# A change to a kernel

A Trainium2 kernel in Tile for eight cores. Each change is traced through the code before it is run; then its result is given, and at the end why.

## The inputs

From the reference program:

~~~python
kernel_name = 'mk_xattn_ffn_d2_seqx_r8_83f753'
~~~

The reference program's inputs, by name, type and shape, before any split over the cores:

~~~text
x: bfloat16 [8, 128, 512]
ctx_4096: bfloat16 [8, 128, 512]
L0_xattn_Wq: bfloat16 [512, 512]
L0_xattn_bq: bfloat16 [512]
L0_xattn_Wk: bfloat16 [512, 128]
L0_xattn_bk: bfloat16 [128]
L0_xattn_Wv: bfloat16 [512, 128]
L0_xattn_bv: bfloat16 [128]
L0_xattn_Wo: bfloat16 [512, 512]
L0_xattn_bo: bfloat16 [512]
L0_ffn_gate_w: bfloat16 [16, 512]
L0_ffn_bias: bfloat16 [16]
L0_ffn_Wg: bfloat16 [16, 256, 512]
L0_ffn_Wu: bfloat16 [16, 256, 512]
L0_ffn_Wd: bfloat16 [16, 512, 256]
L0_ffn_Sg: bfloat16 [256, 512]
L0_ffn_Su: bfloat16 [256, 512]
L0_ffn_Sd: bfloat16 [512, 256]
L1_xattn_Wq: bfloat16 [512, 4096]
L1_xattn_Wk: bfloat16 [512, 512]
L1_xattn_Wv: bfloat16 [512, 512]
L1_xattn_Wo: bfloat16 [4096, 512]
L1_ffn_weight: bfloat16 [512, 512]
L1_ffn_lora_A: bfloat16 [8, 512, 16]
L1_ffn_lora_B: bfloat16 [8, 16, 512]
L1_ffn_gw1: bfloat16 [32, 512]
L1_ffn_gb1: bfloat16 [32]
L1_ffn_ln_gamma: bfloat16 [32]
L1_ffn_ln_beta: bfloat16 [32]
L1_ffn_gw2: bfloat16 [8, 32]
L1_ffn_gb2: bfloat16 [8]
~~~

## The kernel

This version passes the check below.

~~~python
import math
from concourse import mybir
from concourse.masks import make_identity
from concourse.kernels.custom_comms.mesh import tile_mesh_allgather_device, tile_mesh_alltoall_device
BF = mybir.dt.bfloat16
HF = mybir.dt.float16
F32 = mybir.dt.float32
ACT = mybir.ActivationFunctionType
ALU = mybir.AluOpType
AX = mybir.AxisListType
G8 = [list(range(8))]
ALLAX = ("core_a", "core_b", "hbm")
def input_shard_spec():
    return {
        "x": (ALLAX, None, None),
        "ctx_4096": (ALLAX, None, None),
        "L0_ffn_Wg": (ALLAX, None, None),
        "L0_ffn_Wu": (ALLAX, None, None),
        "L0_ffn_Wd": (ALLAX, None, None),
    }
def kernel(tc, ins, outs):
    nc = tc.nc
    out = outs[0]
    P = 128
    V, S, T, GP = nc.vector, nc.scalar, nc.tensor, nc.gpsimd
    with tc.tile_pool(name="w", bufs=1) as wp, tc.tile_pool(name="sb", bufs=1) as sb, \
            tc.tile_pool(name="wk", bufs=3) as wk, tc.psum_pool(name="ps", bufs=2) as ps:
        def load(name, shape, ap, dt=BF, tag=None, bufs=1):
            t = wp.tile(shape, dt, name=name, tag=tag or name, bufs=bufs)
            nc.sync.dma_start(out=t[:], in_=ap)
            return t
        def kview(ap):
            return ap.rearrange("(k p) n -> p k n", p=P)
        def bcast(name, ap, n):
            return load(name, [P, n], ap.rearrange("(o n) -> o n", o=1).to_broadcast([P, n]))
        x = load("x", [P, 512], ins["x"][0, :, :])
        ctx = load("ctx", [P, 512], ins["ctx_4096"][0, :, :])
        wq0 = sb.tile([P, 4, 512], BF, name="wq0", tag="s4a")
        nc.sync.dma_start(out=wq0[:], in_=kview(ins["L0_xattn_Wq"][:, :]))
        wk0 = load("wk0", [P, 4, 128], kview(ins["L0_xattn_Wk"][:, :]))
        bk = bcast("bk", ins["L0_xattn_bk"], 128)
        bq = bcast("bq", ins["L0_xattn_bq"], 512)
        wg_r = load("wg_r", [P, 4, 512], ins["L0_ffn_Wg"].rearrange("e (c p) h -> p (e c) h", p=P), tag="raw4", bufs=3)
        wu_r = load("wu_r", [P, 4, 512], ins["L0_ffn_Wu"].rearrange("e (c p) h -> p (e c) h", p=P), tag="raw4", bufs=3)
        wv0 = load("wv0", [P, 4, 128], kview(ins["L0_xattn_Wv"][:, :]))
        bv = bcast("bv", ins["L0_xattn_bv"], 128)
        wo0 = sb.tile([P, 4, 512], BF, name="wo0", tag="s4b")
        nc.sync.dma_start(out=wo0[:], in_=kview(ins["L0_xattn_Wo"][:, :]))
        bo = bcast("bo", ins["L0_xattn_bo"], 512)
        sg_r = load("sg_r", [P, 2, 512], kview(ins["L0_ffn_Sg"][:, :]))
        su_r = load("su_r", [P, 2, 512], kview(ins["L0_ffn_Su"][:, :]))
        sd_r = load("sd_r", [P, 4, 256], kview(ins["L0_ffn_Sd"][:, :]))
        gw_r = load("gw_r", [16, 512], ins["L0_ffn_gate_w"][:, :])
        gbias = bcast("gbias", ins["L0_ffn_bias"], 16)
        wd_r = load("wd_r", [P, 8, 256], ins["L0_ffn_Wd"].rearrange("e (c p) i -> p (e c) i", p=P), tag="raw4", bufs=3)
        wk1 = load("wk1", [P, 4, 512], kview(ins["L1_xattn_Wk"][:, :]))
        wv1 = load("wv1", [P, 4, 512], kview(ins["L1_xattn_Wv"][:, :]))
        gw1_r = load("gw1_r", [32, 512], ins["L1_ffn_gw1"][:, :])
        gw2_r = wp.tile([8, 33], BF, name="gw2_r")
        nc.sync.dma_start(out=gw2_r[:, 0:32], in_=ins["L1_ffn_gw2"][:, :])
        nc.sync.dma_start(out=gw2_r[:, 32:33], in_=ins["L1_ffn_gb2"].rearrange("(p o) -> p o", o=1))
        gb1 = bcast("gb1", ins["L1_ffn_gb1"], 32)
        lnp = wp.tile([32, 2], BF, name="lnp")
        nc.sync.dma_start(out=lnp[:, 0:1], in_=ins["L1_ffn_ln_gamma"].rearrange("(p o) -> p o", o=1))
        nc.sync.dma_start(out=lnp[:, 1:2], in_=ins["L1_ffn_ln_beta"].rearrange("(p o) -> p o", o=1))
        w1_r = load("w1_r", [P, 4, 512], kview(ins["L1_ffn_weight"][:, :]), tag="raw4", bufs=3)
        la = wp.tile([P, 4, 8, 16], BF, name="la")
        for k in range(4):
            nc.sync.dma_start(out=la[:, k], in_=ins["L1_ffn_lora_A"][:, k * P:(k + 1) * P, :].rearrange("e p r -> p e r"))
        lb = load("lb", [P, 512], ins["L1_ffn_lora_B"].rearrange("e r o -> (e r) o"))
        wq1 = wp.tile([P, 4, 4096], BF, name="wq1")
        wq1v = kview(ins["L1_xattn_Wq"][:, :])
        wo1 = wp.tile([P, 32, 512], BF, name="wo1")
        wo1v = kview(ins["L1_xattn_Wo"][:, :])
        ET = mybir.EngineType
        with tc.manual_schedule(engines={ET.PE, ET.Activation, ET.DVE}):
            ident = wp.tile([P, P], BF, name="ident")
            make_identity(nc, ident[:])
            identh = wp.tile([P, P], HF, name="identh")
            make_identity(nc, identh[:])
            ones = wp.tile([P, P], HF, name="ones")
            V.memset(ones[:], 1.0)
            mhalf = wp.tile([P, 1], F32, name="mhalf")
            V.memset(mhalf[:], -0.5)
            onesb = wp.tile([P, P], BF, name="onesb")
            V.memset(onesb[:], 1.0)
            def mmt():
                return ps.tile([P, 512], F32, tag="mm", name="mm", bufs=2)
            def bigt():
                return ps.tile([P, 2, 512], F32, tag="big", name="big", bufs=2)
            def trt(dt=BF, tag="tr"):
                return ps.tile([P, 8, P], dt, tag=tag, name="tr", bufs=2 if tag == "mm" else 1)
            def vcopy(o, i):
                V.tensor_copy(o, i)
            def scopy(o, i):
                S.copy(o, i)
            def transposes(pairs_in, dest, eng, tag="tr"):
                dt = pairs_in[0].dtype
                t = trt(dt, tag)
                n = len(pairs_in)
                rows = pairs_in[0].shape[0]
                for i, a in enumerate(pairs_in):
                    T.transpose(t[:, i, 0:rows], a, (ident if dt == BF else identh)[0:rows, 0:rows])
                eng(dest, t[:, 0:n, 0:rows])
            def rstd(chunks, st=None, n=2):
                if st is None:
                    n = len(chunks)
                    st = wk.tile([P, 2, 6], F32, tag="st", name="st")
                    for i, c in enumerate(chunks):
                        V.bn_stats(st[:, i, :], c)
                mv = wk.tile([P, 2], F32, tag="mv", name="mv")
                V.bn_aggr(mv[:], st[:, 0:n, :])
                rs = wk.tile([P, 1], F32, tag="rs", name="rs")
                V.tensor_scalar(mv[:, 1:2], mv[:, 1:2], 1e-5, None, ALU.add)
                GP.tensor_tensor(rs[:], mv[:, 1:2], mhalf[:], ALU.pow)
                return mv[:, 0:1], rs[:]
            def halves(t):
                return [t[:, 0:256], t[:, 256:512]]
            def ln_hi(src, chunks, name, st=None):
                m, r = rstd(chunks, st)
                t = sb.tile([P, 512], HF, name=name, tag="lnh")
                V.tensor_scalar(t[:], src, m, r, ALU.subtract, ALU.mult)
                return t, m, r
            def tr512(src, name, eng, ptag="tr", tag=None):
                d = sb.tile([P, 4, P], src.dtype, name=name, tag=tag or name)
                transposes([src[:, k * P:(k + 1) * P] for k in range(4)], d[:], eng, ptag)
                return d
            def warmup(n):
                b = bigt()
                for i in range(n):
                    T.matmul(b[:, 0, :], identh[:], xall[:, 0, :], start=True, stop=True)
            ctxT = tr512(ctx, "ctxT", scopy, "aux")
            xn, _, _ = ln_hi(x[:], [x[:]], "xn")
            kpad = sb.tile([P, 8, 32], HF, name="kpad")
            GP.memset(kpad[:], 0.0)
            GP.memset(kpad[:, :, 16:17], 1.0)
            qpad = [sb.tile([P, 4, 4, 32], HF, name=f"qpad{i}") for i in range(2)]
            for q in qpad:
                GP.memset(q[:], 0.0)
            vaug = sb.tile([P, 8, 17], HF, name="vaug")
            GP.memset(vaug[:, :, 16:17], 1.0)
            identf = wp.tile([P, P], F32, name="identf")
            make_identity(nc, identf[:])
            sel2 = wp.tile([2, 2, P], HF, name="sel2")
            GP.memset(sel2[:], 0.0)
            for e in range(2):
                GP.affine_select(out=sel2[:, e, :], in_=sel2[:, e, :], compare_op=ALU.not_equal, fill=1.0, base=-e,
                                 pattern=[[0, P]], channel_multiplier=1)
            xb = sb.tile([P, 512], F32, name="xb", tag="f2", bufs=2)
            GP.tensor_tensor(xb[:], x[:], bo[:], ALU.add)
            xT = tr512(xn, "xT", vcopy, tag="xT")
            tk = mmt()
            for k in range(4):
                T.matmul(tk[:, 0:128], ctxT[:, k, :], wk0[:, k, :], start=(k == 0), stop=(k == 3))
            V.tensor_tensor(kpad[:, :, 0:16], tk[:, 0:128].rearrange("p (h d) -> p h d", h=8),
                            bk[:].rearrange("p (h d) -> p h d", h=8), ALU.add)
            kT = sb.tile([P, 2, P], HF, name="kT")
            tq = [mmt(), None]
            for hh in range(2):
                if hh:
                    tq[1] = ps.tile([P, 512], F32, tag="aux", name="tq1", bufs=1)
                for k in range(4):
                    T.matmul(tq[hh][:, 0:256], xT[:, k, :], wq0[:, k, hh * 256:(hh + 1) * 256], start=(k == 0), stop=(k == 3))
                V.tensor_tensor(qpad[hh][:, :, :, 0:16], tq[hh][:, 0:256].rearrange("p (j g d) -> p g j d", j=4, g=4),
                                bq[:, hh * 256:(hh + 1) * 256].rearrange("p (j g d) -> p g j d", j=4, g=4), ALU.add)
                if not hh:
                    transposes([kpad[:, h2 * 4:(h2 + 1) * 4, :].rearrange("p a b -> p (a b)") for h2 in range(2)], kT[:], scopy)
            def qtrans(hh, name, eng, tag="tr"):
                qT = sb.tile([P, 4, P], HF, name=name, tag=name)
                transposes([qpad[hh][:, g].rearrange("p a b -> p (a b)") for g in range(4)], qT[:], eng, tag)
                return qT
            qT1 = [qtrans(0, "qT00", vcopy), None]
            qT1[1] = qtrans(1, "qT01", scopy, "aux")
            wgT = sb.tile([P, 4, 4, P], BF, name="wgT")
            wuT = sb.tile([P, 4, 4, P], BF, name="wuT")
            sgT = sb.tile([P, 2, 4, P], BF, name="sgT")
            suT = sb.tile([P, 2, 4, P], BF, name="suT")
            sdT = sb.tile([P, 2, 4, P], BF, name="sdT")
            wdT = sb.tile([P, 2, 2, 4, P], BF, name="wdT")
            gwT = sb.tile([P, 4, 16], F32, name="gwT")
            def wgu(r, d, ec, eng, tag="mm"):
                transposes([r[:, ec + a, k * P:(k + 1) * P] for a in range(2) for k in range(4)],
                           d[:, ec:ec + 2].rearrange("p a k i -> p (a k) i"), eng, tag)
            def wsd(r, d, eng, tag="mm"):
                transposes([r[:, hc, c * P:(c + 1) * P] for c in range(2) for hc in range(4)],
                           d.rearrange("p c h n -> p (c h) n"), eng, tag)
            mxs = [sb.tile([P, 4, 4], F32, name=f"mx{hh}") for hh in range(2)]
            def S0(hh, jp):
                b = bigt()
                for j2 in range(2):
                    hj = jp * 2 + j2
                    pr = slice(32 * hj, 32 * hj + 32)
                    for g in range(4):
                        T.matmul(b[:, j2, g * P:(g + 1) * P], qT1[hh][pr, g, :], kT[pr, hh, :], start=True, stop=True)
                V.tensor_reduce(mxs[hh][:, jp * 2:jp * 2 + 2, :], b[:].rearrange("p j (g k) -> p j g k", g=4), AX.X, ALU.max)
            def negmax(hh):
                V.tensor_scalar(qpad[hh][:, :, :, 16], mxs[hh][:].rearrange("p j g -> p g j"), -1.0, None, ALU.mult)
            pT0 = sb.tile([P, 8, 512], HF, name="pT0", tag="A8")
            def ST0(hh, jp, qT2):
                b = bigt()
                for j2 in range(2):
                    hj = jp * 2 + j2
                    pr = slice(32 * hj, 32 * hj + 32)
                    T.matmul(b[:, j2, :], kT[pr, hh, :], qT2[pr].rearrange("p a b -> p (a b)"), start=True, stop=True)
                h0 = hh * 4 + jp * 2
                S.activation(pT0[:, h0:h0 + 2, :], b[:], ACT.Exp, scale=0.25)
            S0(0, 0)
            S0(0, 1)
            wgu(wg_r, wgT, 0, scopy)
            wgu(wg_r, wgT, 2, scopy)
            S0(1, 0)
            negmax(0)
            t = ps.tile([P, 512], F32, tag="aux", name="tv", bufs=1)
            for k in range(4):
                T.matmul(t[:, 0:128], ctxT[:, k, :], wv0[:, k, :], start=(k == 0), stop=(k == 3))
            S0(1, 1)
            qT2a = qtrans(0, "qT00", scopy)
            V.tensor_tensor(vaug[:, :, 0:16], t[:, 0:128].rearrange("p (h d) -> p h d", h=8),
                            bv[:].rearrange("p (h d) -> p h d", h=8), ALU.add)
            negmax(1)
            ST0(0, 0, qT2a)
            qT2b = qtrans(1, "qT01", vcopy)
            wgu(wu_r, wuT, 0, vcopy)
            ST0(0, 1, qT2a)
            wgu(wu_r, wuT, 2, vcopy, "aux")
            ST0(1, 0, qT2b)
            wgu(sg_r, sgT, 0, vcopy)
            ST0(1, 1, qT2b)
            y0 = sb.tile([P, 512], HF, name="y0")
            y0T = sb.tile([P, 4, P], HF, name="y0T", tag="xT")
            def AV0(hh):
                t = mmt()
                for j in range(4):
                    for g in range(4):
                        i = j * 4 + g
                        T.matmul(t[:, i * 17:(i + 1) * 17], pT0[:, hh * 4 + j, g * P:(g + 1) * P], vaug[:, hh * 4 + j, :],
                                 start=True, stop=True)
                tv = t[:, 0:272].rearrange("p (i d) -> p i d", d=17)
                rc = wk.tile([P, 16], F32, tag="rc", name="rc")
                V.reciprocal(rc[:], tv[:, :, 16])
                V.tensor_tensor(y0[:, hh * 256:(hh + 1) * 256].rearrange("p (i d) -> p i d", d=16), tv[:, :, 0:16],
                                rc[:].unsqueeze(2).to_broadcast([P, 16, 16]), ALU.mult)
            def Y0(hh):
                transposes([y0[:, k * P:(k + 1) * P] for k in (2 * hh, 2 * hh + 1)], y0T[:, 2 * hh:2 * hh + 2, :], vcopy)
            AV0(0)
            wgu(su_r, suT, 0, vcopy, "aux")
            Y0(0)
            AV0(1)
            wsd(sd_r, sdT[:], scopy, "aux")
            Y0(1)
            t = mmt()
            for k in range(4):
                T.matmul(t[:], y0T[:, k, :], wo0[:, k, :], start=(k == 0), stop=(k == 3))
            x1 = sb.tile([P, 512], F32, name="x1", tag="f2", bufs=2)
            V.tensor_tensor(x1[:], t[:], xb[:], ALU.add)
            wsd(wd_r[:, 0:4], wdT[:, 0], scopy, "aux")
            transposes([gw_r[:, k * P:(k + 1) * P] for k in range(4)], gwT[:], scopy, "mm")
            wsd(wd_r[:, 4:8], wdT[:, 1], scopy, "aux")
            xh, m_, r_ = ln_hi(x1[:], [x1[:]], "x1n")
            xhT = tr512(xh, "xhT", scopy)
            xall = sb.tile([P, 8, 4 * P], HF, name="xall", tag="B8")
            tile_mesh_allgather_device(tc, xall[:], xhT[:].rearrange("p k t -> p (k t)"), "R p f -> S p R f", replica_groups=G8)
            xf = sb.tile([P, 512], F32, name="xf", tag="fa")
            V.tensor_scalar(xf[:], x1[:], m_, r_, ALU.subtract, ALU.mult)
            gb05 = sb.tile([P, 16], F32, name="gb05")
            V.tensor_scalar(gb05[:], gbias[:], 0.5, None, ALU.add)
            t = mmt()
            for k in range(4):
                T.transpose(t[:, k * P:(k + 1) * P], xf[:, k * P:(k + 1) * P], identf[:])
            xfT = sb.tile([P, 4, P], F32, name="xfT", tag="fb")
            S.copy(xfT[:], t[:].rearrange("p (k n) -> p k n", k=4))
            g_ = bigt()
            for i, w_ in ((0, sgT), (1, suT)):
                for c in range(2):
                    for k in range(4):
                        T.matmul(g_[:, i, c * P:(c + 1) * P], w_[:, c, k, :], xhT[:, k, :], start=(k == 0), stop=(k == 3))
                if i == 0:
                    t = mmt()
                    for k in range(4):
                        T.matmul(t[:, 0:16], xfT[:, k, :], gwT[:, k, :], start=(k == 0), stop=(k == 3))
            th = wk.tile([P, 16], F32, tag="th", name="th")
            S.activation(th[:], t[:, 0:16], ACT.Tanh, scale=0.5)
            sc = sb.tile([P, 16], F32, name="sc")
            V.scalar_tensor_tensor(sc[:], th[:], 0.5, gb05[:], ALU.mult, ALU.add)
            m8 = wk.tile([P, 8], F32, tag="m8", name="m8")
            V.max(m8[:], sc[:])
            msk = sb.tile([P, 16], F32, name="msk")
            V.scalar_tensor_tensor(msk[:], sc[:], m8[:, 3:4], sc[:], ALU.is_ge, ALU.mult)
            den = wk.tile([P, 2], F32, tag="den", name="den")
            V.tensor_reduce(den[:, 0:1], m8[:, 0:4], AX.X, ALU.add)
            V.tensor_scalar(den[:, 0:1], den[:, 0:1], 1e-20, None, ALU.add)
            V.reciprocal(den[:, 1:2], den[:, 0:1])
            cw = sb.tile([P, 16], HF, name="cw")
            V.tensor_scalar(cw[:], msk[:], den[:, 1:2], None, ALU.mult)
            kT1 = sb.tile([P, 4, 256], HF, name="kT1")
            v1 = sb.tile([P, 2, 512], HF, name="v1")
            def k1(srcT, c, eng):
                t = mmt()
                for j in range(4):
                    for k in range(4):
                        T.matmul(t[:, j * P:(j + 1) * P], wk1[:, k, j * P:(j + 1) * P], srcT[:, k, :],
                                 start=(k == 0), stop=(k == 3))
                eng(kT1[:, :, c * P:(c + 1) * P], t[:].rearrange("p (j n) -> p j n", j=4))
            def v1_(srcT, c, eng):
                t = mmt()
                for k in range(4):
                    T.matmul(t[:], srcT[:, k, :], wv1[:, k, :], start=(k == 0), stop=(k == 3))
                eng(v1[:, c, :], t[:])
            k1(ctxT, 0, scopy)
            tt = trt(HF)
            T.transpose(tt[0:16, 0, :], cw[:], identh[:])
            cwT = sb.tile([16, P], HF, name="cwT")
            V.tensor_copy(cwT[:], tt[0:16, 0, :])
            cwall = sb.tile([2, 8, P], HF, name="cwall")
            tile_mesh_alltoall_device(tc, cwall[:], cwT[:], "R (S e) t -> S e R t", sizes={"S": 8}, replica_groups=G8)
            GP.tensor_copy(wq1[0:2, 0, 0:4096:1024], cwall[0:2, 0, 0:4])
            for j in range(4):
                nc.sync.dma_start(out=wq1[:, :, j * 1024:(j + 1) * 1024], in_=wq1v[:, :, j * 1024:(j + 1) * 1024])
            sgl = wk.tile([P, 512], HF, tag="sgl", name="sgl", bufs=2)
            S.activation(sgl[:, 0:256], g_[:, 0, 0:256], ACT.Silu)
            zs = sb.tile([P, 2, P], HF, name="zs")
            V.tensor_tensor(zs[:].rearrange("p a b -> p (a b)"), sgl[:, 0:256], g_[:, 1, 0:256], ALU.mult)
            t = mmt()
            for c in range(2):
                T.matmul(t[:], zs[:, c, :], sdT[:, c].rearrange("p a b -> p (a b)"), start=(c == 0), stop=(c == 1))
            x1s = sb.tile([P, 512], F32, name="x1s", tag="f2", bufs=2)
            V.tensor_tensor(x1s[:], t[:], x1[:], ALU.add)
            cwb = sb.tile([P, 2, 1024], HF, name="cwb", tag="c4")
            zT = sb.tile([P, 4, 1024], HF, name="zT", tag="A8")
            obuf = [sb.tile([P, 8, 256], HF, name=f"obuf{i}", tag=("s4a", "s4b")[i]) for i in range(2)]
            xv = xall[:].rearrange("p r (k t) -> p r k t", k=4)
            zus = {}
            def GU(hf, ec):
                b = bigt()
                for w_, i in ((wgT, 0), (wuT, 1)):
                    for k in range(4):
                        T.matmul(b[:, i, :], w_[:, ec, k, :], xv[:, hf * 4:(hf + 1) * 4, k, :],
                                 start=(k == 0), stop=(k == 3))
                sgl = wk.tile([P, 512], HF, tag="sgl", name="sgl", bufs=2)
                S.activation(sgl[:], b[:, 0, :], ACT.Silu)
                zu = wk.tile([P, 512], HF, tag="zu", name="zu", bufs=3)
                V.tensor_tensor(zu[:], sgl[:], b[:, 1, :], ALU.mult)
                zus[hf, ec] = zu
            def Z(hf, ec):
                V.tensor_tensor(zT[:, ec, hf * 512:(hf + 1) * 512], zus[hf, ec][:], cwb[:, ec // 2, hf * 512:(hf + 1) * 512], ALU.mult)
            GU(0, 0)
            GU(0, 1)
            for h2 in range(2):
                for e in range(2):
                    t = mmt()
                    T.matmul(t[:], sel2[:, e, :], cwall[:, h2 * 4:(h2 + 1) * 4, :].rearrange("p a b -> p (a b)"),
                             start=True, stop=True)
                    scopy(cwb[:, e, h2 * 512:(h2 + 1) * 512], t[:])
            order = [(hf, ec) for hf in range(2) for ec in range(4)]
            for i in range(2, 8):
                GU(*order[i])
                Z(*order[i - 2])
            warm = wk.tile([P, 1], F32, tag="warm", name="warm")
            S.activation(warm[:], cwb[:, 0, 0:1], ACT.Exp, scale=0.0)
            Z(1, 2)
            Z(1, 3)
            oall = [sb.tile([P, 8, 256], HF, name=f"oall{i}") for i in range(2)]
            def down(half):
                for rp in range(4):
                    t = mmt()
                    for r in (2 * rp, 2 * rp + 1):
                        for ec in range(4):
                            T.matmul(t[:, (r % 2) * 256:(r % 2 + 1) * 256], zT[:, ec, r * P:(r + 1) * P],
                                     wdT[:, ec // 2, ec % 2, 2 * half:2 * half + 2].rearrange("p a b -> p (a b)"),
                                     start=(ec == 0), stop=(ec == 3))
                    (vcopy if rp % 2 else scopy)(obuf[half][:, 2 * rp:2 * rp + 2, :], t[:].rearrange("p (r n) -> p r n", r=2))
            down(0)
            down(1)
            with tc.collective(replica_groups=G8, shared_outs=[oall[0][:], oall[1][:]], sems=2) as cc:
                for half in range(2):
                    cc.remote_dma_broadcast_einops(oall[half][:], obuf[half][:], remote_sem=cc.sems[half],
                                                   rearrange="R P S F -> S P R F")
                for half in range(2):
                    cc.wait_inc(cc.sems[half], 16, acquire=[oall[half][:]])
            v1_(ctxT, 0, scopy)
            w1T = sb.tile([P, 4, 4, P], BF, name="w1T", tag="c4")
            for k in range(0, 4, 2):
                transposes([w1_r[:, oc, (k + a) * P:(k + a + 1) * P] for a in range(2) for oc in range(4)],
                           w1T[:, k:k + 2].rearrange("p a o n -> p (a o) n"), scopy, "aux")
            gw1T = sb.tile([P, 4, 32], F32, name="gw1T")
            gw1b = sb.tile([P, 4, 32], BF, name="gw1b")
            tt = trt(BF)
            for k in range(4):
                T.transpose(tt[:, k, 0:32], gw1_r[:, k * P:(k + 1) * P], ident[0:32, 0:32])
            T.transpose(tt[0:33, 4, 0:8], gw2_r[:], ident[0:8, 0:8])
            V.tensor_copy(gw1T[:], tt[:, 0:4, 0:32])
            V.tensor_copy(gw1b[:], tt[:, 0:4, 0:32])
            gw2T = sb.tile([33, 8], F32, name="gw2T")
            V.tensor_copy(gw2T[:], tt[0:33, 4, 0:8])
            t = mmt()
            for k in range(4):
                T.matmul(t[:, 0:32], onesb[:], gw1b[:, k, :], start=(k == 0), stop=(k == 3))
            ncs = sb.tile([P, 32], F32, name="ncs")
            V.tensor_scalar(ncs[:], t[:, 0:32], -1.0, None, ALU.mult)
            lnpf = sb.tile([32, 2], F32, name="lnpf")
            V.tensor_copy(lnpf[:], lnp[:])
            warmup(3)
            x2 = sb.tile([P, 512], F32, name="x2", tag="f2", bufs=2)
            st2 = wk.tile([P, 2, 6], F32, tag="st", name="st")
            for half in range(2):
                t = mmt()
                hs = slice(half * 256, half * 256 + 256)
                for r in range(8):
                    T.matmul(t[:, 0:256], identh[:], oall[half][:, r, :], start=(r == 0), stop=(r == 7))
                V.tensor_tensor(x2[:, hs], t[:, 0:256], x1s[:, hs], ALU.add)
                V.bn_stats(st2[:, half, :], x2[:, hs])
                if half == 0:
                    warmup(2)
            GP.tensor_copy(wo1[0:1, 0:32:8, 0], oall[1][0:1, 0, 0:4])
            for j in range(4):
                nc.sync.dma_start(out=wo1[:, j * 8:(j + 1) * 8, :], in_=wo1v[:, j * 8:(j + 1) * 8, :])
            warmup(8)
            xn2, _, _ = ln_hi(x2[:], None, "xn2", st2)
            x2T = tr512(xn2, "x2T", vcopy)
            sc1 = 1.0 / math.sqrt(128.0)
            oT = sb.tile([P, 32, P], HF, name="oT", tag="A8")
            qTs, prs, pTs = {}, {}, {}
            def QT(i):
                t = mmt()
                for h in range(4):
                    hd = i * 4 + h
                    for k in range(4):
                        T.matmul(t[:, h * P:(h + 1) * P], wq1[:, k, hd * P:(hd + 1) * P], x2T[:, k, :],
                                 start=(k == 0), stop=(k == 3))
                qTs[i] = wk.tile([P, 4, P], HF, tag="qTj", name="qTj", bufs=2)
                V.tensor_copy(qTs[i][:], t[:].rearrange("p (h t) -> p h t", h=4))
            def SM(i):
                j = i // 2
                b = bigt()
                bv_ = b[:].rearrange("p a (b n) -> p (a b) n", b=2)
                for h in range(4):
                    T.matmul(bv_[:, h, :], qTs[i][:, h, :], kT1[:, j, :], start=True, stop=True)
                mx1 = wk.tile([P, 4], F32, tag="mx1", name="mx1")
                V.tensor_reduce(mx1[:], bv_, AX.X, ALU.max)
                nm = wk.tile([P, 4], F32, tag="nm", name="nm")
                V.tensor_scalar(nm[:], mx1[:], -sc1, None, ALU.mult)
                pr = wk.tile([P, 4, 256], HF, tag="pr", name="pr", bufs=3)
                ls = wk.tile([P, 4], F32, tag="ls", name="ls")
                for h in range(4):
                    S.activation(pr[:, h, :], bv_[:, h, :], ACT.Exp, bias=nm[:, h:h + 1], scale=sc1, accum_out=ls[:, h:h + 1])
                prs[i] = pr, ls
            def NO(i):
                pr, ls = prs[i]
                rl = wk.tile([P, 4], F32, tag="rl", name="rl")
                V.reciprocal(rl[:], ls[:])
                GP.tensor_tensor(pr[:], pr[:], rl[:].unsqueeze(2).to_broadcast([P, 4, 256]), ALU.mult)
            def TR(i):
                pTs[i] = wk.tile([P, 4, 2, P], HF, tag="pTj", name="pTj", bufs=2)
                transposes([prs[i][0][:, h, c * P:(c + 1) * P] for h in range(4) for c in range(2)],
                           pTs[i][:].rearrange("p h c n -> p (h c) n"), scopy)
            def AV(i):
                j = i // 2
                t = mmt()
                for c in range(2):
                    T.matmul(t[:], v1[:, c, j * P:(j + 1) * P], pTs[i][:, :, c, :], start=(c == 0), stop=(c == 1))
                V.tensor_copy(oT[:, i * 4:i * 4 + 4, :], t[:].rearrange("p (h n) -> p h n", h=4))
            QT(0)
            k1(x2T, 1, vcopy)
            SM(0)
            QT(1)
            v1_(x2T, 1, scopy)
            for i in range(1, 8):
                SM(i)
                NO(i - 1)
                if i < 7:
                    QT(i + 1)
                if i >= 3:
                    AV(i - 3)
                if i >= 2:
                    TR(i - 2)
            NO(7)
            wo_ = [ps.tile([P, 512], F32, tag="aux", name="wo_", bufs=1), mmt()]
            def WO(h0, h1, half):
                hs = slice(half * 256, half * 256 + 256)
                for hd in range(h0, h1):
                    T.matmul(wo_[half][:, 0:256], oT[:, hd, :], wo1[:, hd, hs], start=(hd == 0), stop=(hd == 31))
            AV(5)
            WO(0, 24, 0)
            TR(6)
            AV(6)
            WO(0, 28, 1)
            TR(7)
            WO(24, 28, 0)
            AV(7)
            x3 = sb.tile([P, 512], F32, name="x3", tag="f2", bufs=2)
            for half in range(2):
                hs = slice(half * 256, half * 256 + 256)
                WO(28, 32, half)
                V.tensor_tensor(x3[:, hs], wo_[half][:, 0:256], x2[:, hs], ALU.add)
            x3T = sb.tile([P, 4, P], F32, name="x3T", tag="fb")
            for half in range(2):
                t = bigt()
                for k in range(2):
                    kk = half * 2 + k
                    T.transpose(t[:, 0, k * P:(k + 1) * P], x3[:, kk * P:(kk + 1) * P], identf[:])
                S.copy(x3T[:, half * 2:half * 2 + 2, :], t[:, 0, 0:256].rearrange("p (k n) -> p k n", k=2))
            th_ = mmt()
            for k in range(4):
                T.matmul(th_[:, 0:32], x3T[:, k, :], gw1T[:, k, :], start=(k == 0), stop=(k == 3))
            warmup(2)
            yh, m_, r_ = ln_hi(x3[:], halves(x3), "x3n")
            h0 = sb.tile([P, 32], F32, name="h0")
            V.scalar_tensor_tensor(h0[:], ncs[:], m_, th_[:, 0:32], ALU.mult, ALU.add)
            h1 = sb.tile([P, 32], F32, name="h1")
            V.scalar_tensor_tensor(h1[:], h0[:], r_, gb1[:], ALU.mult, ALU.add)
            st = wk.tile([P, 2, 6], F32, tag="st", name="st")
            V.bn_stats(st[:, 0, :], h1[:])
            yhT = tr512(yh, "yhT", scopy, tag="x2T")
            m, r = rstd(None, st, 1)
            V.tensor_scalar(h1[:], h1[:], m, r, ALU.subtract, ALU.mult)
            tA = mmt()
            for k in range(4):
                T.matmul(tA[:, 0:P], yhT[:, k, :], la[:, k].rearrange("p e r -> p (e r)"), start=(k == 0), stop=(k == 3))
            tmpA = sb.tile([P, P], F32, name="tmpA")
            S.copy(tmpA[:], tA[:, 0:P])
            o_ = bigt()
            def main(half):
                for k in range(4):
                    T.matmul(o_[:, half, 0:256], yhT[:, k, :], w1T[:, k, 2 * half:2 * half + 2].rearrange("p a b -> p (a b)"),
                             start=(k == 0), stop=False)
            main(0)
            t = mmt()
            T.transpose(t[0:32, 0:P], h1[:], identf[:])
            h1T = sb.tile([33, P], F32, name="h1T")
            GP.memset(h1T[32:33, :], 1.0)
            S.activation(h1T[0:32, :], t[0:32, 0:P], ACT.Relu, scale=lnpf[:, 0:1], bias=lnpf[:, 1:2])
            gt = mmt()
            T.matmul(gt[:, 0:8], h1T[:], gw2T[:], start=True, stop=True)
            m8b = sb.tile([P, 8], F32, name="m8b")
            V.max(m8b[:], gt[:, 0:8])
            mkx = sb.tile([P, 2, 8, 16], HF, name="mkx")
            for q in range(2):
                V.tensor_scalar(mkx[:, q], gt[:, 0:8].unsqueeze(2).to_broadcast([P, 8, 16]), m8b[:, q:q + 1], None, ALU.is_equal)
            t = mmt()
            for q in range(2):
                T.matmul(t[:, q:q + 1], mkx[:, q].rearrange("p e r -> p (e r)"), ones[:, 0:1], start=True, stop=True)
            main(1)
            cnt = sb.tile([P, 2], F32, name="cnt")
            V.tensor_copy(cnt[:], t[:, 0:2])
            cntall = sb.tile([P, 8, 2], F32, name="cntall")
            tile_mesh_allgather_device(tc, cntall[:], cnt[:], "R p f -> S p R f", replica_groups=G8)
            dv = wk.tile([P, 4], F32, tag="dv", name="dv")
            V.tensor_tensor(dv[:, 0:1], m8b[:, 0:1], m8b[:, 1:2], ALU.subtract)
            S.activation(dv[:, 1:2], dv[:, 0:1], ACT.Tanh, scale=0.5)
            V.tensor_scalar(dv[:, 2:3], dv[:, 1:2], 0.5 / 16, 0.5 / 16, ALU.mult, ALU.add)
            V.tensor_scalar(dv[:, 3:4], dv[:, 1:2], -0.5 / 16, 0.5 / 16, ALU.mult, ALU.add)
            tmpB = sb.tile([P, 2, P], HF, name="tmpB")
            for q in range(2):
                V.scalar_tensor_tensor(tmpB[:, q], tmpA[:], dv[:, 2 + q:3 + q], mkx[:, q].rearrange("p e r -> p (e r)"),
                                       ALU.mult, ALU.mult)
            tb = sb.tile([P, 2, P], HF, name="tb")
            transposes([tmpB[:, q] for q in range(2)], tb[:], scopy)
            ctot = wk.tile([P, 2], F32, tag="ctot", name="ctot")
            V.tensor_reduce(ctot[:], cntall[:].rearrange("p r q -> p q r"), AX.X, ALU.add)
            al = wk.tile([P, 2], F32, tag="al", name="al")
            V.tensor_scalar(al[:], ctot[:], 384.0, None, ALU.is_le)
            tba = sb.tile([P, P], HF, name="tba")
            V.tensor_scalar(tba[:], tb[:, 0], al[:, 0:1], None, ALU.mult)
            tbs = sb.tile([P, P], HF, name="tbs")
            V.scalar_tensor_tensor(tbs[:], tb[:, 1], al[:, 1:2], tba[:], ALU.mult, ALU.add)
            fin = [sb.tile([P, 8, 256], BF, name=f"fin{i}", tag=f"oall{i}") for i in range(2)]
            x4 = [sb.tile([P, 256], BF, name=f"x4{i}") for i in range(2)]
            for half in range(2):
                hs = slice(half * 256, half * 256 + 256)
                T.matmul(o_[:, half, 0:256], tbs[:], lb[:, hs], start=False, stop=True)
                V.tensor_tensor(x4[half][:], o_[:, half, 0:256], x3[:, hs], ALU.add)
            with tc.collective(replica_groups=G8, shared_outs=[fin[0][:], fin[1][:]], sems=2) as cc:
                for half in range(2):
                    cc.remote_dma_broadcast_einops(fin[half][:], x4[half][:], remote_sem=cc.sems[half],
                                                   repeat="R p f -> S p R f")
                for half in range(2):
                    cc.wait_inc(cc.sems[half], 16, acquire=[fin[half][:]])
            for half in range(2):
                nc.sync.dma_start(out=out.rearrange("r p f -> p r f")[:, :, half * 256:half * 256 + 256], in_=fin[half][:])
~~~

## The check

Each version is built for the chip and then run in the instruction-level simulator with its race detector on. The run must end, and the outputs must be finite and agree with the reference within bounds. A version can fail by a data race, a semaphore race, a deadlock, NaN or inf, wrong values, a read of memory that it has not written, or a refusal by the build. The simulator fills memory that was never written with NaN and refuses most reads of bytes that still belong to an earlier tile. Tile gives a tile its slot at its first write; tiles of one tag take their slots in the order in which the code first writes them, while other ready work may be reordered; a deadlock over slots is found when the kernel is built.

## Change 1, to the kernel above

~~~diff
--- before.py
+++ after.py
@@ -208,23 +208,21 @@
             S0(0, 1)
             wgu(wg_r, wgT, 0, scopy)
             wgu(wg_r, wgT, 2, scopy)
+            negmax(0)
             S0(1, 0)
-            negmax(0)
             t = ps.tile([P, 512], F32, tag="aux", name="tv", bufs=1)
             for k in range(4):
                 T.matmul(t[:, 0:128], ctxT[:, k, :], wv0[:, k, :], start=(k == 0), stop=(k == 3))
+            qT2a = qtrans(0, "qT00", scopy)
             S0(1, 1)
-            qT2a = qtrans(0, "qT00", scopy)
+            negmax(1)
+            wgu(wu_r, wuT, 0, vcopy)
+            ST0(0, 0, qT2a)
+            ST0(0, 1, qT2a)
+            qT2b = qtrans(1, "qT01", vcopy)
             V.tensor_tensor(vaug[:, :, 0:16], t[:, 0:128].rearrange("p (h d) -> p h d", h=8),
                             bv[:].rearrange("p (h d) -> p h d", h=8), ALU.add)
-            negmax(1)
-            ST0(0, 0, qT2a)
-            qT2b = qtrans(1, "qT01", vcopy)
-            wgu(wu_r, wuT, 0, vcopy)
-            ST0(0, 1, qT2a)
-            wgu(wu_r, wuT, 2, vcopy, "aux")
             ST0(1, 0, qT2b)
-            wgu(sg_r, sgT, 0, vcopy)
             ST0(1, 1, qT2b)
             y0 = sb.tile([P, 512], HF, name="y0")
             y0T = sb.tile([P, 4, P], HF, name="y0T", tag="xT")
@@ -243,19 +241,20 @@
             def Y0(hh):
                 transposes([y0[:, k * P:(k + 1) * P] for k in (2 * hh, 2 * hh + 1)], y0T[:, 2 * hh:2 * hh + 2, :], vcopy)
             AV0(0)
-            wgu(su_r, suT, 0, vcopy, "aux")
+            wgu(wu_r, wuT, 2, vcopy, "aux")
             Y0(0)
             AV0(1)
-            wsd(sd_r, sdT[:], scopy, "aux")
+            t = bigt()
+            for k in range(2):
+                T.matmul(t[:, 0, :], y0T[:, k, :], wo0[:, k, :], start=(k == 0), stop=False)
             Y0(1)
-            t = mmt()
-            for k in range(4):
-                T.matmul(t[:], y0T[:, k, :], wo0[:, k, :], start=(k == 0), stop=(k == 3))
+            for k in range(2, 4):
+                T.matmul(t[:, 0, :], y0T[:, k, :], wo0[:, k, :], start=False, stop=(k == 3))
             x1 = sb.tile([P, 512], F32, name="x1", tag="f2", bufs=2)
-            V.tensor_tensor(x1[:], t[:], xb[:], ALU.add)
-            wsd(wd_r[:, 0:4], wdT[:, 0], scopy, "aux")
-            transposes([gw_r[:, k * P:(k + 1) * P] for k in range(4)], gwT[:], scopy, "mm")
-            wsd(wd_r[:, 4:8], wdT[:, 1], scopy, "aux")
+            V.tensor_tensor(x1[:], t[:, 0, :], xb[:], ALU.add)
+            wgu(sg_r, sgT, 0, scopy)
+            wgu(su_r, suT, 0, scopy)
+            transposes([gw_r[:, k * P:(k + 1) * P] for k in range(4)], gwT[:], scopy, "aux")
             xh, m_, r_ = ln_hi(x1[:], [x1[:]], "x1n")
             xhT = tr512(xh, "xhT", scopy)
             xall = sb.tile([P, 8, 4 * P], HF, name="xall", tag="B8")
@@ -269,17 +268,19 @@
                 T.transpose(t[:, k * P:(k + 1) * P], xf[:, k * P:(k + 1) * P], identf[:])
             xfT = sb.tile([P, 4, P], F32, name="xfT", tag="fb")
             S.copy(xfT[:], t[:].rearrange("p (k n) -> p k n", k=4))
+            wsd(sd_r, sdT[:], vcopy, "aux")
+            t = mmt()
+            for k in range(4):
+                T.matmul(t[:, 0:16], xfT[:, k, :], gwT[:, k, :], start=(k == 0), stop=(k == 3))
+            th = wk.tile([P, 16], F32, tag="th", name="th")
+            S.activation(th[:], t[:, 0:16], ACT.Tanh, scale=0.5)
+            warm = wk.tile([P, 2], F32, tag="warm", name="warm")
+            S.activation(warm[:, 0:1], th[:, 0:1], ACT.Silu)
             g_ = bigt()
             for i, w_ in ((0, sgT), (1, suT)):
                 for c in range(2):
                     for k in range(4):
                         T.matmul(g_[:, i, c * P:(c + 1) * P], w_[:, c, k, :], xhT[:, k, :], start=(k == 0), stop=(k == 3))
-                if i == 0:
-                    t = mmt()
-                    for k in range(4):
-                        T.matmul(t[:, 0:16], xfT[:, k, :], gwT[:, k, :], start=(k == 0), stop=(k == 3))
-            th = wk.tile([P, 16], F32, tag="th", name="th")
-            S.activation(th[:], t[:, 0:16], ACT.Tanh, scale=0.5)
             sc = sb.tile([P, 16], F32, name="sc")
             V.scalar_tensor_tensor(sc[:], th[:], 0.5, gb05[:], ALU.mult, ALU.add)
             m8 = wk.tile([P, 8], F32, tag="m8", name="m8")
@@ -292,21 +293,7 @@
             V.reciprocal(den[:, 1:2], den[:, 0:1])
             cw = sb.tile([P, 16], HF, name="cw")
             V.tensor_scalar(cw[:], msk[:], den[:, 1:2], None, ALU.mult)
-            kT1 = sb.tile([P, 4, 256], HF, name="kT1")
-            v1 = sb.tile([P, 2, 512], HF, name="v1")
-            def k1(srcT, c, eng):
-                t = mmt()
-                for j in range(4):
-                    for k in range(4):
-                        T.matmul(t[:, j * P:(j + 1) * P], wk1[:, k, j * P:(j + 1) * P], srcT[:, k, :],
-                                 start=(k == 0), stop=(k == 3))
-                eng(kT1[:, :, c * P:(c + 1) * P], t[:].rearrange("p (j n) -> p j n", j=4))
-            def v1_(srcT, c, eng):
-                t = mmt()
-                for k in range(4):
-                    T.matmul(t[:], srcT[:, k, :], wv1[:, k, :], start=(k == 0), stop=(k == 3))
-                eng(v1[:, c, :], t[:])
-            k1(ctxT, 0, scopy)
+            wsd(wd_r[:, 0:4], wdT[:, 0], vcopy, "aux")
             tt = trt(HF)
             T.transpose(tt[0:16, 0, :], cw[:], identh[:])
             cwT = sb.tile([16, P], HF, name="cwT")
@@ -320,11 +307,27 @@
             S.activation(sgl[:, 0:256], g_[:, 0, 0:256], ACT.Silu)
             zs = sb.tile([P, 2, P], HF, name="zs")
             V.tensor_tensor(zs[:].rearrange("p a b -> p (a b)"), sgl[:, 0:256], g_[:, 1, 0:256], ALU.mult)
-            t = mmt()
-            for c in range(2):
-                T.matmul(t[:], zs[:, c, :], sdT[:, c].rearrange("p a b -> p (a b)"), start=(c == 0), stop=(c == 1))
+            wsd(wd_r[:, 4:8], wdT[:, 1], vcopy, "aux")
+            kT1 = sb.tile([P, 4, 256], HF, name="kT1")
+            v1 = sb.tile([P, 2, 512], HF, name="v1")
+            def k1(srcT, c, eng):
+                t = mmt()
+                for j in range(4):
+                    for k in range(4):
+                        T.matmul(t[:, j * P:(j + 1) * P], wk1[:, k, j * P:(j + 1) * P], srcT[:, k, :],
+                                 start=(k == 0), stop=(k == 3))
+                eng(kT1[:, :, c * P:(c + 1) * P], t[:].rearrange("p (j n) -> p j n", j=4))
+            def v1_(srcT, c, eng):
+                t = mmt()
+                for k in range(4):
+                    T.matmul(t[:], srcT[:, k, :], wv1[:, k, :], start=(k == 0), stop=(k == 3))
+                eng(v1[:, c, :], t[:])
             x1s = sb.tile([P, 512], F32, name="x1s", tag="f2", bufs=2)
-            V.tensor_tensor(x1s[:], t[:], x1[:], ALU.add)
+            def shared_down():
+                t = mmt()
+                for c in range(2):
+                    T.matmul(t[:], zs[:, c, :], sdT[:, c].rearrange("p a b -> p (a b)"), start=(c == 0), stop=(c == 1))
+                V.tensor_tensor(x1s[:], t[:], x1[:], ALU.add)
             cwb = sb.tile([P, 2, 1024], HF, name="cwb", tag="c4")
             zT = sb.tile([P, 4, 1024], HF, name="zT", tag="A8")
             obuf = [sb.tile([P, 8, 256], HF, name=f"obuf{i}", tag=("s4a", "s4b")[i]) for i in range(2)]
@@ -338,25 +341,27 @@
                                  start=(k == 0), stop=(k == 3))
                 sgl = wk.tile([P, 512], HF, tag="sgl", name="sgl", bufs=2)
                 S.activation(sgl[:], b[:, 0, :], ACT.Silu)
-                zu = wk.tile([P, 512], HF, tag="zu", name="zu", bufs=3)
+                zu = wk.tile([P, 512], HF, tag="zu", name="zu", bufs=4)
                 V.tensor_tensor(zu[:], sgl[:], b[:, 1, :], ALU.mult)
                 zus[hf, ec] = zu
             def Z(hf, ec):
                 V.tensor_tensor(zT[:, ec, hf * 512:(hf + 1) * 512], zus[hf, ec][:], cwb[:, ec // 2, hf * 512:(hf + 1) * 512], ALU.mult)
+            order = [(hf, ec) for hf in range(2) for ec in range(4)]
             GU(0, 0)
             GU(0, 1)
+            shared_down()
+            GU(0, 2)
             for h2 in range(2):
                 for e in range(2):
                     t = mmt()
                     T.matmul(t[:], sel2[:, e, :], cwall[:, h2 * 4:(h2 + 1) * 4, :].rearrange("p a b -> p (a b)"),
                              start=True, stop=True)
-                    scopy(cwb[:, e, h2 * 512:(h2 + 1) * 512], t[:])
-            order = [(hf, ec) for hf in range(2) for ec in range(4)]
-            for i in range(2, 8):
+                    (vcopy if e else scopy)(cwb[:, e, h2 * 512:(h2 + 1) * 512], t[:])
+            Z(0, 0)
+            for i in range(3, 8):
                 GU(*order[i])
                 Z(*order[i - 2])
-            warm = wk.tile([P, 1], F32, tag="warm", name="warm")
-            S.activation(warm[:], cwb[:, 0, 0:1], ACT.Exp, scale=0.0)
+            S.activation(warm[:, 1:2], cwb[:, 0, 0:1], ACT.Exp, scale=0.0)
             Z(1, 2)
             Z(1, 3)
             oall = [sb.tile([P, 8, 256], HF, name=f"oall{i}") for i in range(2)]
@@ -377,44 +382,45 @@
                                                    rearrange="R P S F -> S P R F")
                 for half in range(2):
                     cc.wait_inc(cc.sems[half], 16, acquire=[oall[half][:]])
-            v1_(ctxT, 0, scopy)
-            w1T = sb.tile([P, 4, 4, P], BF, name="w1T", tag="c4")
-            for k in range(0, 4, 2):
-                transposes([w1_r[:, oc, (k + a) * P:(k + a + 1) * P] for a in range(2) for oc in range(4)],
-                           w1T[:, k:k + 2].rearrange("p a o n -> p (a o) n"), scopy, "aux")
-            gw1T = sb.tile([P, 4, 32], F32, name="gw1T")
-            gw1b = sb.tile([P, 4, 32], BF, name="gw1b")
-            tt = trt(BF)
-            for k in range(4):
-                T.transpose(tt[:, k, 0:32], gw1_r[:, k * P:(k + 1) * P], ident[0:32, 0:32])
-            T.transpose(tt[0:33, 4, 0:8], gw2_r[:], ident[0:8, 0:8])
-            V.tensor_copy(gw1T[:], tt[:, 0:4, 0:32])
-            V.tensor_copy(gw1b[:], tt[:, 0:4, 0:32])
-            gw2T = sb.tile([33, 8], F32, name="gw2T")
-            V.tensor_copy(gw2T[:], tt[0:33, 4, 0:8])
-            t = mmt()
-            for k in range(4):
-                T.matmul(t[:, 0:32], onesb[:], gw1b[:, k, :], start=(k == 0), stop=(k == 3))
-            ncs = sb.tile([P, 32], F32, name="ncs")
-            V.tensor_scalar(ncs[:], t[:, 0:32], -1.0, None, ALU.mult)
-            lnpf = sb.tile([32, 2], F32, name="lnpf")
-            V.tensor_copy(lnpf[:], lnp[:])
-            warmup(3)
+            k1(ctxT, 0, scopy)
             x2 = sb.tile([P, 512], F32, name="x2", tag="f2", bufs=2)
             st2 = wk.tile([P, 2, 6], F32, tag="st", name="st")
-            for half in range(2):
+            def x2sum(half):
                 t = mmt()
                 hs = slice(half * 256, half * 256 + 256)
                 for r in range(8):
                     T.matmul(t[:, 0:256], identh[:], oall[half][:, r, :], start=(r == 0), stop=(r == 7))
                 V.tensor_tensor(x2[:, hs], t[:, 0:256], x1s[:, hs], ALU.add)
                 V.bn_stats(st2[:, half, :], x2[:, hs])
-                if half == 0:
-                    warmup(2)
+            x2sum(0)
+            v1_(ctxT, 0, scopy)
+            x2sum(1)
+            w1T = sb.tile([P, 4, 4, P], BF, name="w1T", tag="c4")
+            for k in range(0, 4, 2):
+                transposes([w1_r[:, oc, (k + a) * P:(k + a + 1) * P] for a in range(2) for oc in range(4)],
+                           w1T[:, k:k + 2].rearrange("p a o n -> p (a o) n"), scopy, "aux" if k else "mm")
+            gw1T = sb.tile([P, 4, 32], F32, name="gw1T")
+            gw1b = sb.tile([P, 4, 32], BF, name="gw1b")
+            gw2T = sb.tile([33, 8], F32, name="gw2T")
+            ncs = sb.tile([P, 32], F32, name="ncs")
+            lnpf = sb.tile([32, 2], F32, name="lnpf")
+            def small_weights():
+                tt = trt(BF, "aux")
+                for k in range(4):
+                    T.transpose(tt[:, k, 0:32], gw1_r[:, k * P:(k + 1) * P], ident[0:32, 0:32])
+                T.transpose(tt[0:33, 4, 0:8], gw2_r[:], ident[0:8, 0:8])
+                S.copy(gw1T[:], tt[:, 0:4, 0:32])
+                S.copy(gw1b[:], tt[:, 0:4, 0:32])
+                S.copy(gw2T[:], tt[0:33, 4, 0:8])
+                S.copy(lnpf[:], lnp[:])
+                t = ps.tile([P, 512], F32, tag="aux", name="cs", bufs=1)
+                for k in range(4):
+                    T.matmul(t[:, 0:32], onesb[:], gw1b[:, k, :], start=(k == 0), stop=(k == 3))
+                S.mul(ncs[:], t[:, 0:32], -1.0)
             GP.tensor_copy(wo1[0:1, 0:32:8, 0], oall[1][0:1, 0, 0:4])
             for j in range(4):
                 nc.sync.dma_start(out=wo1[:, j * 8:(j + 1) * 8, :], in_=wo1v[:, j * 8:(j + 1) * 8, :])
-            warmup(8)
+            warmup(5)
             xn2, _, _ = ln_hi(x2[:], None, "xn2", st2)
             x2T = tr512(xn2, "x2T", vcopy)
             sc1 = 1.0 / math.sqrt(128.0)
@@ -427,8 +433,8 @@
                     for k in range(4):
                         T.matmul(t[:, h * P:(h + 1) * P], wq1[:, k, hd * P:(hd + 1) * P], x2T[:, k, :],
                                  start=(k == 0), stop=(k == 3))
-                qTs[i] = wk.tile([P, 4, P], HF, tag="qTj", name="qTj", bufs=2)
-                V.tensor_copy(qTs[i][:], t[:].rearrange("p (h t) -> p h t", h=4))
+                qTs[i] = wk.tile([P, 4, P], HF, tag="qTj", name="qTj", bufs=3)
+                (scopy if i < 3 else vcopy)(qTs[i][:], t[:].rearrange("p (h t) -> p h t", h=4))
             def SM(i):
                 j = i // 2
                 b = bigt()
@@ -448,7 +454,11 @@
                 pr, ls = prs[i]
                 rl = wk.tile([P, 4], F32, tag="rl", name="rl")
                 V.reciprocal(rl[:], ls[:])
-                GP.tensor_tensor(pr[:], pr[:], rl[:].unsqueeze(2).to_broadcast([P, 4, 256]), ALU.mult)
+                if i == 7:
+                    for h in range(4):
+                        V.tensor_scalar(pr[:, h, :], pr[:, h, :], rl[:, h:h + 1], None, ALU.mult)
+                else:
+                    GP.tensor_tensor(pr[:], pr[:], rl[:].unsqueeze(2).to_broadcast([P, 4, 256]), ALU.mult)
             def TR(i):
                 pTs[i] = wk.tile([P, 4, 2, P], HF, tag="pTj", name="pTj", bufs=2)
                 transposes([prs[i][0][:, h, c * P:(c + 1) * P] for h in range(4) for c in range(2)],
@@ -459,39 +469,54 @@
                 for c in range(2):
                     T.matmul(t[:], v1[:, c, j * P:(j + 1) * P], pTs[i][:, :, c, :], start=(c == 0), stop=(c == 1))
                 V.tensor_copy(oT[:, i * 4:i * 4 + 4, :], t[:].rearrange("p (h n) -> p h n", h=4))
+            wo_ = []
+            def WO(heads):
+                if not wo_:
+                    wo_.append(ps.tile([P, 512], F32, tag="aux", name="wo_", bufs=1))
+                for hd in heads:
+                    T.matmul(wo_[0][:], oT[:, hd, :], wo1[:, hd, :], start=(hd == 0), stop=(hd == 27))
+            k1(x2T, 1, vcopy)
             QT(0)
-            k1(x2T, 1, vcopy)
             SM(0)
             QT(1)
             v1_(x2T, 1, scopy)
-            for i in range(1, 8):
+            SM(1)
+            QT(2)
+            small_weights()
+            NO(0)
+            SM(2)
+            NO(1)
+            QT(3)
+            TR(0)
+            for i in range(3, 8):
                 SM(i)
                 NO(i - 1)
                 if i < 7:
                     QT(i + 1)
-                if i >= 3:
-                    AV(i - 3)
-                if i >= 2:
-                    TR(i - 2)
+                AV(i - 3)
+                TR(i - 2)
+                if i >= 5:
+                    WO(range((i - 5) * 4, (i - 4) * 4))
             NO(7)
-            wo_ = [ps.tile([P, 512], F32, tag="aux", name="wo_", bufs=1), mmt()]
-            def WO(h0, h1, half):
-                hs = slice(half * 256, half * 256 + 256)
-                for hd in range(h0, h1):
-                    T.matmul(wo_[half][:, 0:256], oT[:, hd, :], wo1[:, hd, hs], start=(hd == 0), stop=(hd == 31))
             AV(5)
-            WO(0, 24, 0)
+            WO(range(12, 16))
             TR(6)
+            WO(range(16, 20))
             AV(6)
-            WO(0, 28, 1)
+            WO(range(20, 24))
             TR(7)
-            WO(24, 28, 0)
+            WO(range(24, 28))
+            x3p = sb.tile([P, 512], F32, name="x3p", tag="fa")
+            V.tensor_tensor(x3p[:], wo_[0][:], x2[:], ALU.add)
+            warmup(4)
             AV(7)
             x3 = sb.tile([P, 512], F32, name="x3", tag="f2", bufs=2)
             for half in range(2):
                 hs = slice(half * 256, half * 256 + 256)
-                WO(28, 32, half)
-                V.tensor_tensor(x3[:, hs], wo_[half][:, 0:256], x2[:, hs], ALU.add)
+                t = mmt()
+                for hd in range(28, 32):
+                    T.matmul(t[:, 0:256], oT[:, hd, :], wo1[:, hd, hs], start=(hd == 28), stop=(hd == 31))
+                V.tensor_tensor(x3[:, hs], t[:, 0:256], x3p[:, hs], ALU.add)
             x3T = sb.tile([P, 4, P], F32, name="x3T", tag="fb")
             for half in range(2):
                 t = bigt()
~~~

### Trace

1. Diff inventory, in order.
 - S0/ST0 section: `negmax(0)`, `qT2a`, `negmax(1)`, the `wu_r` transposes and the `vaug` add move. Tags: mm, big, tr, aux, qT00, qT01.
 - AV0/Y0 section: the output projection goes from `mmt()` to `bigt()` plane 0, split around `Y0(1)`. The `sg_r`, `su_r` and `gw_r` transposes move (mm, aux).
 - Gate: the `sd_r` transposes move later, to just before the gate matmul, and the gate matmul moves ahead of `g_`. `warm` becomes `[P, 2]` and gains a Silu.
 - `k1`/`v1_` definitions move, `wd_r` transposes move to DVE copies on aux, and `shared_down()` is deferred.
 - GU/Z: tag `zu` bufs 3 to 4, three GU before the cwb copies, cwb copies split over ACT and DVE.
 - After the collective: `k1(ctxT, 0)`, `x2sum`, `small_weights()`, warmup counts.
 - Attention 1: tag `qTj` bufs 2 to 3, QT copies on ACT for i < 3, `NO(7)` on DVE, WO in one aux bank for heads 0-27, new `x3p` in tag fa, heads 28-31 in mm tiles.

2. S0/ST0. `negmax(0)` reads `mxs[0]`, complete after `S0(0, 1)`. `qT2a` takes the single qT00 slot; its old readers are the `S0(0, *)` matmuls, earlier on PE. `qT2b` takes qT01 after both `S0(1, *)`. Is tile `tv` in aux overwritten before the `vaug` add? Between them only mm, big and tr tiles are written; the next aux write is `wgu(wu_r, wuT, 2, vcopy, "aux")` after `AV0(0)`. Closed.

3. Split projection. k=0 starts, k=1..3 accumulate into `t[:, 0, :]`, 512 fp32, one bank. `Y0(1)` transposes into tr, another bank, so no start flag clears the open group. The Trainium skill (PSUM page) limits the clearing to one bank × quadrants. `y0T` halves 0:2 and 2:4 are written before their matmuls.

4. Gate and shared expert. `sgT` and `suT` are written by ACT before `g_`, and `gwT` before the gate matmul. `sdT` is written by DVE and next read in `shared_down()`. `g_` holds one big slot until `zs`; `GU(0, 0)` takes the other, and `GU(0, 1)` waits for the `zs` multiply, which precedes it on DVE. `warm[:, 0:1]` reads `th`, already written.

5. f2 has two slots: xb, x1, x1s, x2, x3. x1s is first written after xb's last read. x2 needs x1 free, which `shared_down()` gives before `x2sum(0)`. x3 needs x1s free, after `x2sum(1)`. No cycle.

6. GU/Z by hand. GU 0, 1, 2; Z 0; at i=3 GU 3 and Z 1; at i=5 GU 5 and Z 3; at i=7 GU 7 and Z 5; then Z 6 and Z 7. Each chunk is scaled once, with at most three or four `zu` live. The cwb copies write disjoint regions from separate mm banks. `w1T` takes c4 after Z and the Exp warm on ACT.

7. Weights. `small_weights` writes `gw1T`, `gw1b`, `gw2T`, `lnpf` and `ncs` before any reader. Its `tt` and `cs` share aux; `cs` waits for the ACT copies, and those need only the transposes. `k1(ctxT, 0)` and `k1(x2T, 1)` fill both halves of `kT1` before `SM(0)`; both `v1_` calls precede `AV(0)`.

8. Attention slots. pr has 3: `SM(3)` needs `TR(0)`, issued before it; `SM(4)` needs `TR(1)`, issued at i=3; `SM(7)` needs `TR(4)`, at i=6. pTj has 2: `TR(2)` at i=4 needs `AV(0)` at i=3; `TR(7)` needs `AV(5)`, already issued. qTj has 3: `QT(3)` needs `SM(0)`. `NO(7)` on DVE waits for `SM(7)`'s exps, which precede `TR(5)`'s copy on ACT and depend on nothing later. No slot cycle.

9. WO order: i=5 heads 0-3, i=6 4-7, i=7 8-11, then 12-15, 16-19, 20-23, 24-27. Head 27 needs `AV(6)`, issued earlier. Start occurs only at hd 0, and no other aux tile is written until `x3p` reads the bank. Heads 28-31 come after `AV(7)` with start at 28. The sum is complete: x2 + 0-27 + 28-31. `x3p` takes fa after xf's transposes. Values close.

10. PSUM: mm 2 + big 4 + tr 1 + aux 1 = 8 banks, unchanged.

11. SBUF: does the kernel have room for `bufs=4` on zu and `bufs=3` on qTj, +1024 B each? Bytes per partition, each slot rounded to 32.
 - wp: x, ctx, wk0, bk, bq 4352; raw4 3×4096 = 12288; wv0, bv, bo 2304; sg_r, su_r, sd_r 6144; gw_r, gbias 1056; wk1, wv1 8192; gw1_r, gw2_r, gb1, lnp 1216; la, lb 2048; wq1, wo1 65536; identities, ones, mhalf, sel2 2080. Sum 105216.
 - sb, first part: s4a, s4b 8192; ctxT, lnh 2048; kpad 512; qpad 2048; vaug 288; f2 4096; xT 1024; kT 512; qT00, qT01 2048; wgT, wuT 8192; sgT, suT, sdT 6144; wdT 4096; gwT, mx 384. Running 39584.
 - sb, rest: A8 8192; y0, xhT 2048; B8 8192; fa, fb 4096; gb05, sc, msk, cw 224; kT1, v1 4096; cwT, cwall 2304; zs 512; c4 4096; oall 8192; gw1T, gw1b, gw2T, ncs, lnpf 960; x2T 1024; h0, h1, tmpA, h1T 1280; m8b, mkx, cnt, cntall 640; tmpB, tb, tba, tbs 1536; x4 1024. Sum 88000.
 - wk: st 192, rc 192, th 192; mv, rs, m8, den, warm, mx1, nm, ls, rl, dv, ctot, al at 96 = 1152; sgl 2048; zu 4096; qTj 3072; pr 6144; pTj 4096. Sum 21184.
 - Total 214400.

12. The Trainium skill's SBUF page gives 224 KiB active less 16 KiB of descriptor scratch, about 208 KiB = 212992 B. The total exceeds it by 1408 B. The kernel before the change sums to 212352, 640 B under, so the count agrees with a version that builds. Could rounding explain the excess? Dropping all padding saves roughly 900 B and leaves the total near 213500, still over. Could lifetimes help? Each tag in the three open pools keeps its own slots, and `x3p` already reuses fa. The diff frees no tag. Space taken inside the mesh helpers is not printed; it could only add.

13. Weighing. Data flow, accumulation groups and slot order all close; the riskiest access there is the long-held aux accumulation, closed by `x3p` being its sole reader before any new aux tile. The one fault met is space: two extra 1 KiB slots pass a limit that had only 640 B of slack. It would be met at allocation, before any run. The remaining doubt is the exact usable limit, stated as approximate. Forecast: the build refuses for lack of SBUF.

Verdict before the run: the build refuses it (chance of passing: 32 in 100).

### Result

The version was refused by the build.

~~~text
ValueError: Not enough space for pool "wk" with 20.6875 kb per partition, max_allocated=0 in MemoryType.SB. There was 19.15625 kb per partition left
Pool allocated at kernel.py:33
~~~

## Trying a fix

Steps 11 and 12 found it: "wk" asks 20.6875 kb, the counted 21184 B, with 19.15625 kb, 19616 B, left, so 1568 B are missing. Neither added slot alone recovers that; letting `qTj` reuse `zu`'s dead slots does, with both depths kept.

~~~diff
--- before.py
+++ after.py
@@ -434,5 +434,5 @@
                         T.matmul(t[:, h * P:(h + 1) * P], wq1[:, k, hd * P:(hd + 1) * P], x2T[:, k, :],
                                  start=(k == 0), stop=(k == 3))
-                qTs[i] = wk.tile([P, 4, P], HF, tag="qTj", name="qTj", bufs=3)
+                qTs[i] = wk.tile([P, 4, P], HF, tag="zu", name="qTj", bufs=4)
                 (scopy if i < 3 else vcopy)(qTs[i][:], t[:].rearrange("p (h t) -> p h t", h=4))
             def SM(i):
~~~

Both tiles take 1024 B, so dropping the three `qTj` slots brings "wk" to 18112 B, 1504 B below what is left and below the earlier kernel's 19136 B. Every `zu` is last read by a `Z` issued before `down(0)`, well ahead of `QT(0)`, so the shared ring adds no cycle; `QT(4)` waits only for `SM(0)`. The remaining risk is a race, deadlock or value fault elsewhere in the large reordering, hidden by the refusal; steps 8 and 9 hold against the code. Chance of passing: 85 in 100.

The patched version passed the check.

The run confirms that one shared ring brings `wk` within the room left, and that the check passes; the patched version was not run on a chip. The patch cures the fault and keeps both depths. It gives up separate slots, so a `qTj` write may wait for an old `zu` read. "`QT(4)` waits only for `SM(0)`" holds for that ring alone: `QT(4)` also needs a free mm tile.

## Why change 1 failed

Without `offset=`, a tag reserves its slots for the whole life of its pool, so tiles under different tags of pools that are open together cannot reuse each other's bytes even when one tile's last read precedes the other's first write. The three pools at the head of `kernel` are open together, so `wk` gets what `w` and `sb` leave. Before the change 480 B of slack protected these lines; `x3p` adds nothing, since it shares tag `fa`.

On a chip. The build refuses this version, so no program exists and nothing reaches a chip.

The trace in hindsight. Steps 11 and 12 decided it, with the right cause: the `wk` sum agrees exactly with the build's figure.

Step 12's "exceeds it by 1408 B" and "640 B under" are correct differences from its assumed limit of 212992 B, but the build's limit is lower: the real excess is 1568 B, and the slack before the change was 480 B. Step 13 is therefore false in "only 640 B of slack". With 193216 B counted for the first two pools, the build's figures imply a limit of 212832 B, 160 B below the assumed 212992 B; what takes those bytes is not printed.

Step 6 is false in "separate mm banks": four tiles rotate over two mm banks.

The doubt over the usable limit is settled against the failing version. The patched version passed with both depths kept, so space was the fault that stopped it.

To carry over. When a change raises `bufs` in a nearly full SBUF, add up every tag's slots in bytes against the room left. Within one open pool, tiles placed without `offset=` whose uses do not overlap share bytes only under one tag.
